# A change to a kernel

A Trainium2 kernel in raw Bass. Each change is traced through the code before it is run; then its result is given, and at the end why.

## The inputs

From the reference program:

~~~python
kernel_name = 'mk_lm_tower_d1_tok_ids1024_r4_df337a'
~~~

The reference program's inputs, by name, type and shape:

~~~text
x: int32 [8, 512]
L0_tok_weight: float32 [8000, 256]
L0_attn_w_aq: float32 [256, 8, 128]
L0_attn_w_ak: float32 [256, 8, 128]
L0_attn_w_av: float32 [256, 8, 128]
L0_attn_w_ao: float32 [8, 128, 256]
L0_ffn_Wr: float32 [256, 8]
L0_ffn_W1: float32 [8, 256, 1024]
L0_ffn_b1: float32 [8, 1024]
L0_ffn_W2: float32 [8, 1024, 256]
L0_ffn_b2: float32 [8, 256]
~~~

## The kernel

This version passes the check below. Parts that the changes do not touch are left out, as marked.

~~~python
import concourse.bass as bass
from concourse import mybir
from concourse.alu_op_type import AluOpType as ALU
from contextlib import ExitStack
F32 = mybir.dt.float32
F32R = mybir.dt.float32r
BF16 = mybir.dt.bfloat16
I32 = mybir.dt.int32
ACT = mybir.ActivationFunctionType
AX = mybir.AxisListType
P = 128
B, T, M = 8, 512, 256
H, D = 8, 128
VOCAB = 8000
N = B * T
TB = T // P
KT = M // P
NB = N // P
E, DI, TOPK = 8, 1024, 1024
EPS = 1e-5
ROWS = [(3, 0, 0, 0), (2, 1, 0, 512), (0, 1, 384, 896), (1, 0, 0, 1024)]
P_COL = {ib: col for ib, _, _, col in ROWS}
ROW_AT = {ib: k for k, (ib, _, _, _) in enumerate(ROWS)}
P_COLS = sum((ib + 1) * P for ib in range(TB))
PT_COL = {0: 0, 1: 512, 2: 896, 3: 1152}
# ... lines 26 to 32 stand in the diff
            return ctx.enter_context(nc.sbuf_tensor(name, shape, dt))
        def sem(name):
            return ctx.enter_context(nc.semaphore(name))
        w_qkv = {k: [sb(f"w{k}_{p}", [P, KT, H * D], F32R) for p in ("hi", "lo")] for k in "qkv"}
        w_o = [sb(f"wo_{p}", [P, H, M], F32R) for p in ("hi", "lo")]
# ... lines 38 to 43 left out
        xn = h2
# ... lines 45 to 51 left out
        xT = [sb(f"xT_{p}", [P, KT, T], F32R) for p in ("hi", "lo")]
# ... lines 53 to 64 left out
        bank = [ctx.enter_context(nc.psum_tensor(f"bank{i}", [P, 512], F32)) for i in range(8)]
        proj_ps, s_ps, r_ps = bank[0:2], bank[2:4], bank[6:8]
# ... lines 67 to 73 left out
        s = {n: sem(n) for n in names} | shared
        block = ctx.enter_context(nc.Block())
        def after(eng, name, count):
            if isinstance(count, int) and count <= 0:
                return
            eng.wait_ge(s[name], count)
# ... lines 80 to 93 left out
        def _(sp):
            sp.dma_start(ids[:], a["ids"][0]).then_inc(s["ids_in"], 16)
            sp.dma_start(wraw["q"], wsrc["q"]).then_inc(s["wq_in"], 16)
            sp.dma_start(ident[:], a["ident"][:, :]).then_inc(s["tables_in"], 16)
            sp.dma_start(mask_f, a["mask"][:, :]).then_inc(s["tables_in"], 16)
            sp.dma_start(rope_t[:], a["rope"][:, :, :]).then_inc(s["tables_in"], 16)
            sp.wait_ge(s["emb_in"], 16 * TB)
            for k in "kv":
                sp.dma_start(wraw[k], wsrc[k]).then_inc(s[f"w{k}_in"], 16)
            sp.dma_start(wraw_o, a["wo"].rearrange("h d m -> d h m")).then_inc(s["wo_in"], 16)
            sp.dma_start(wr[:], a["wr"].rearrange("(t p) e -> p t e", p=P))\
                .then_inc(s["wr_in"], 16)
            def store_h2(b):
                after(sp, "r_evac", b + 1)
                sp.dma_start(out_b[:, bass.ds(b * TB, TB), :], h2[:]).then_inc(s["h2_out"], 16)
            def store_x2(b):
                after(sp, "x2_ready", TB * (b + 1))
                sp.dma_start(rows_b[:, bass.ds(b * TB, TB), 0:M], x2[:, bass.ds(b * TB, TB), :])\
                    .then_inc(s["x2_out"], 16)
            def body(b, slots, ok):
# ... lines 114 to 117 left out
                sp.dma_start(emb_res[:], emb[:]).then_inc(s["res_in"], 16)
                if len(slots) == H:
                    sp.dma_start(ids[:], a["ids"][b + 1]).then_inc(s["ids_in"], 16)
# ... lines 121 to 125 left out
        def _(pool):
# ... lines 127 to 153 left out
            def norm(b, h, ks):
                alone(pool)
                for k in ks:
                    ib, _, _, col = ROWS[k]
                    pr = prob[:, h % 2, col:col + (ib + 1) * P]
                    nc.gpsimd.tensor_scalar(pr, pr, row_inv[:, h % 2, k:k + 1], 1.0,
                                            ALU.mult, ALU.mult).then_inc(s["norm_done"], 1)
            def add(b, h, x):
# ... lines 162 to 171 left out
                nc.gpsimd.tensor_tensor(cos[:], cos[:], sin[:], ALU.add).then_inc(s[f"{x}_add"], 1)
            def low(b, h, x):
# ... lines 174 to 176 left out
                nc.gpsimd.tensor_tensor(out[1][:, h % 2, :], cos[:], out[0][:, h % 2, :].bitcast(F32),
                                        ALU.subtract).then_inc(s[f"{x}_lo"], 1)
# ... lines 179 to 205 left out
        def _(act):
            def hi_of(out, in_, name):
                nc.scalar.activation(out, in_, ACT.Copy).then_inc(s[name], 1)
# ... lines 209 to 244 left out
            def scaled(out, in_, rstd_of, shift_of, tb):
                return nc.scalar.activation(out, in_, ACT.Identity, bias=shift_of[:, tb:tb + 1],
                                            scale=rstd_of[:, tb:tb + 1])
            def normalise(b):
                after(act, "shift_done", b)
                after(act, "h2_out", 16 * (b - 1))
                after(act, "xt_tr", KT * b)
                for tb in range(TB):
                    last = scaled(xn[:, tb, :], emb[:, tb, :], rstd, shift, tb)
                last.then_inc(s["xn_ready"], 1)
            def normalise2(b):
# ... lines 256 to 258 left out
                for tb in range(TB):
                    scaled(x2[:, b * TB + tb, :], h2[:, tb, :], rstd2, shift2, tb)\
                        .then_inc(s["x2_ready"], 1)
            def v_high(b, h, i):
# ... lines 263 to 265 left out
                hi_of(v[0][:, t, :], proj_ps[i][:], "v_hi")
            for k in "qk":
                act.wait_ge(s[f"w{k}_in"], 16)
                hi_of(w_qkv[k][0][:], wraw[k], "w_hi")
            xt(0)
            act.wait_ge(s["wv_in"], 16)
            hi_of(w_qkv["v"][0][:], wraw["v"], "w_hi")
            def body(b, slots, ok):
                for h in slots:
                    n = b * H + h
                    live = ok(h) and h < H
                    if live:
                        swap(b, h)
                    if h == 5 and not (isinstance(b, int) and b == 0):
# ... lines 280 to 285 stand in the diff
                        after(act, "o_done", n - 3 + 1)
                        after(act, "out_done", n - 3)
                        hi_of(oT[0][:], o_ps[:], "o_hi")
                    if ok(h - 2):
                        t_high(b, h - 2, 0)
# ... lines 291 to 297 left out
                    if isinstance(b, int) and b == 0 and h == 0:
                        act.wait_ge(s["wo_in"], 16)
                        hi_of(w_o[0][:], wraw_o, "w_hi")
# ... lines 301 to 310 left out
        def _(dve):
            def low_of(out, in_, hi, name):
                nc.vector.tensor_tensor(out, in_, hi.bitcast(F32), ALU.subtract)\
                    .then_inc(s[name], 1)
            def stats_of(b, blocks):
                after(dve, "emb_in", (b + 1) * 16 * TB)
                for tb in blocks:
                    nc.vector.bn_stats(stats[:, tb, :], emb[:, tb, :]).then_inc(s["stats_done"], 1)
# ... lines 319 to 330 left out
            def shift_of(b):
                after(dve, "rstd_done", b + 1)
                after(dve, "xn_ready", b)
                nc.vector.scalar_tensor_tensor(shift[:], mean_var[:, :, 0], -1.0, rstd[:],
                                               ALU.mult, ALU.mult).then_inc(s["shift_done"], 1)
# ... lines 336 to 393 left out
            def shift2_of(b):
                after(dve, "rstd2_done", b + 1)
                after(dve, "x2_ready", TB * b)
                nc.vector.scalar_tensor_tensor(shift2[:], mean_var2[:, :, 0], -1.0, rstd2[:],
                                               ALU.mult, ALU.mult).then_inc(s["shift2_done"], 1)
# ... lines 399 to 403 left out
            def side_work(b, h, more, half):
                blocks = range(2 * half, 2 * half + 2)
# ... lines 406 to 421 left out
            def body(b, slots, ok):
                for h in slots:
# ... lines 424 to 444 left out
                    if ok(h - 3):
                        after(dve, "o_hi", n - 3 + 1)
                        low_of(oT[1][:], o_ps[:], oT[0][:], "o_lo")
                    if ok(h - 2):
                        t_low(b, h - 2, 0)
                    if live:
                        for i, t in enumerate(V_SLOT[h]):
                            after(dve, "v_hi", 2 * TB * b + t + 1)
                            low_of(v[1][:, t, :], proj_ps[i][:], v[0][:, t, :], "v_lo")
                    if isinstance(b, int) and b == 0 and h == 1:
                        after(dve, "w_hi", 4)
                        low_of(w_o[1][:], wraw_o, w_o[0][:], "w_lo")
# ... lines 457 to 465 left out
                    if h == 2 and ok(h - 3):
                        evacuate(b - 1)
                    if ok(h - 2):
                        t_low(b, h - 2, 1)
                        t_low(b, h - 2, 2)
# ... lines 471 to 476 stand in the diff
        def _(pe):
            PARTS = [(0, 0), (0, 1), (1, 0)]
            def products(out, pairs, start=True, stop=True):
                todo = [(l[i], r[j]) for l, r in pairs for i, j in PARTS]
                for c, (l, r) in enumerate(todo):
# ... lines 482 to 484 left out
            def xt(b):
                after(pe, "xn_ready", b + 1)
                for kt in range(KT):
                    after(pe, "k_rope" if kt else "q_swap", b * H)
                    for tb in range(TB):
                        last = nc.tensor.transpose(proj_ps[kt][:, tb * P:(tb + 1) * P],
                                                   xn[:, tb, kt * P:(kt + 1) * P], ident[:])
                    last.then_inc(s["xt_tr"], 1)
            def project(b, h, x):
                n = b * H + h
                ps = proj_ps[0 if x == "q" else 1]
                if h == 0:
                    after(pe, "xt_lo", KT * (b + 1))
# ... lines 498 to 503 left out
                products(ps[:], [([w[:, kt, h * D:(h + 1) * D] for w in w_qkv[x]],
                                  [t[:, kt, :] for t in xT]) for kt in range(KT)])\
                    .then_inc(s[f"{x}_proj"], 1)
            def values(b, h, i):
# ... lines 508 to 510 left out
                products(proj_ps[i][:], [([t[:, kt, jb * P:(jb + 1) * P] for t in xT],
                                          [w[:, kt, g * 512:(g + 1) * 512] for w in w_qkv["v"]])
                                         for kt in range(KT)]).then_inc(s["v_proj"], 1)
# ... lines 514 to 604 left out
                    if ok(h - 2):
                        turn(b, h - 2, 2)
            batches(pe, body)
LIST_A = 32
CH = TOPK // P
# ... lines 610 to 616 stand in the diff
            return ctx.enter_context(nc.sbuf_tensor(name, shape, dt))
        def ps(name, shape=(P, 512)):
            return ctx.enter_context(nc.psum_tensor(name, list(shape), F32))
        NG = NB // TB
        EB = NB // 16
        top, total_e = sb("r_top", [P, NB]), sb("r_total", [P, NB])
        logit = sb("r_logit", [P, NB, E])
        stats, mean_var = sb("r_stats", [P, TB, 6]), sb("r_mean_var", [P, TB, 2])
        rstd, neg_half = sb("r_rstd", [P, TB]), sb("r_neg_half", [P, TB])
        groups_f, groups = sb("groups_f", [P, 2, P]), sb("groups", [P, 3, P], BF16)
        expert_i, expert_f = sb("expert_i", [P, E, P // E], I32), sb("expert_f", [P, P])
        own_i, own_f = sb("own_i", [P, 1], I32), sb("own_f", [P, 1])
        x2_flat = x2[:].rearrange("p b m -> p (b m)")
# ... lines 630 to 660 left out
        place = sb("place", [P, E, NB], I32)
        place_a, place_b = sb("place_a", [P, E, NB], I32), sb("place_b", [P, E, NB], I32)
        at_a, at_b = sb("at_a", [P, E, NB], BF16), sb("at_b", [P, E, NB], BF16)
        iota_i = sb("iota_i", [P, LIST_A], I32)
        iota32 = sb("iota32", [P, LIST_A], BF16)
        blk_i = sb("blk_i", [P, NB], I32)
        blk_no = sb("blk_no", [P, NB], BF16)
        tok_i = sb("tok_i", [P, 1], I32)
        tok_no = sb("tok_no", [P, 1])
        hot_a = sb("hot_a", [P, NB, LIST_A], BF16)
        hot_b = sb("hot_b", [P, NB, 3, LIST_A], BF16)
        list_tok = sb("list_tok", [LIST_A, LIST_A])
        list_f = sb("list_f", [LIST_A, LIST_A])
        tokens = [sb(f"tokens{e}", [P, CH], I32) for e in range(E)]
        raw1, raw2 = sb("raw1", [P, KT, DI]), sb("raw2", [P, DT, M])
        w1 = [[sb(f"w1_{i}{p}", [P, KT, DI], F32R) for p in ("hi", "lo")] for i in range(2)]
        w2 = [[sb(f"w2_{i}{p}", [P, DT, M], F32R) for p in ("hi", "lo")] for i in range(2)]
        b1_rows = sb("b1_rows", [E * DT, P])
        b1 = sb("b1", [P, E * DT])
        b1_e = [sb(f"b1_e{i}", [P, DT]) for i in range(2)]
        b2 = from_x2(E * M).rearrange("p (e m) -> p e m", m=M)
        got = [from_x2(CH * ROW).rearrange("p (c m) -> p c m", m=ROW) for i in range(2)]
        gate = [sb(f"gate{i}", [P, CH]) for i in range(2)]
        xT = [[sb(f"e_xT{i}{p}", [P, KT, TOPK], F32R) for p in ("hi", "lo")] for i in range(2)]
        hid = sb("hid", [P, 2, HALF])
        hT = [sb(f"hT_{p}", [P, 4, HALF], F32R) for p in ("hi", "lo")]
        y = [sb(f"y{i}", [P, TB, M]) for i in range(2)]
# ... lines 688 to 700 stand in the diff
        block = ctx.enter_context(nc.Block())
        def after(eng, name, count):
            if isinstance(count, int) and count <= 0:
                return
            eng.wait_ge(s[name], count)
        def alone(eng):
            eng.sem_inc(s["e_apart"], 1)
        last_ps = [*y_ps[1], x_ps, l_ps]
        STEPS = 2 * DT
        RING = 4
        LAG = 2
        def experts(eng, body):
            for e in range(E):
                body(e, e % 2, e + 1 < E, e + 2 < E)
        wide_iota = iota32[:].unsqueeze(1).to_broadcast([P, NB, LIST_A])
        def spread(x, e):
            return x[:, bass.ds(e, 1), :].rearrange("p o b -> p (o b)").unsqueeze(2)\
                .to_broadcast([P, NB, LIST_A])
        first_x_ps = [x_ps, up_ps[1]]
        def hT_at(part, e, t):
            if e == E - 1 and t >= DT + RING:
                return xT[0][part][:].rearrange("p k (h n) -> p (k h) n", n=HALF)[:, t - DT - RING, :]
            return hT[part][:, t % RING, :]
        @block.sync
        def _(sp):
            def load(e):
                after(sp, "w_lo2", 2 * e)
                sp.dma_start(raw1[:], a["w1"][e].rearrange("(t p) n -> p t n", p=P))\
                    .then_inc(s["raw_in"], 16)
                sp.dma_start(raw2[:], a["w2"][e].rearrange("(t p) m -> p t m", p=P))\
                    .then_inc(s["raw_in"], 16)
            sp.dma_start(groups_f[:], a["groups"][:, :, :]).then_inc(s["c_in"], 16)
            sp.dma_start(b1_rows[:], a["b1"].rearrange("e (t p) -> (e t) p", p=P))\
                .then_inc(s["c_in"], 16)
            load(0)
# ... lines 736 to 742 stand in the diff
            sp.wait_ge(s["x2_out"], 16 * B)
            sp.dma_start(b2, a["b2"].rearrange("(o e) m -> o e m", o=1).to_broadcast([P, E, M]))\
                .then_inc(s["b2_in"], 16)
            experts(sp, lambda e, i, more, more2: load(e + 1) if more else None)
            for half in range(2):
                sp.wait_ge(s[f"added{half}"], 16 * TB * E)
        @block.gpsimd
        def _(pool):
            nc.gpsimd.memset(neg_half[:], -0.5).then_inc(s["r_const"], 1)
            nc.gpsimd.iota(expert_i[:], [[1, E], [0, P // E]], base=0, channel_multiplier=0)\
                .then_inc(s["c_const"], 1)
            nc.gpsimd.iota(tok_i[:], [[1, 1]], base=0, channel_multiplier=1)\
                .then_inc(s["c_const"], 1)
            pool.wait_ge(s["r_const"], 1)
            pool.wait_ge(s["r_aggr"], 1)
            nc.gpsimd.tensor_scalar(rstd[:], mean_var[:, :, 1], EPS, None, ALU.add)\
                .then_inc(s["r_eps"], 1)
            pool.wait_ge(s["r_eps"], 1)
            nc.gpsimd.tensor_tensor(rstd[:], rstd[:], neg_half[:], ALU.pow)\
                .then_inc(s["r_rstd"], 1)
            nc.gpsimd.iota(iota_i[:], [[1, LIST_A]], base=0, channel_multiplier=0)\
                .then_inc(s["c_const"], 1)
            nc.gpsimd.iota(blk_i[:], [[1, NB]], base=0, channel_multiplier=0)\
                .then_inc(s["c_const"], 1)
            nc.gpsimd.memset(all_ones[:], 1.0).then_inc(s["c_const"], 1)
            nc.gpsimd.memset(count_act[:, 1:2], 2.0 * P).then_inc(s["c_const"], 1)
            for c, bits in ((cand, BITS[0]), (cand_low, BITS[1])):
                for k in range(3):
                    first = (k + 1) * 4.0 ** (bits // 2 - 1)
                    nc.gpsimd.memset(c[:, k:k + 1], first if k < 2 else 1.0 - 2.0 * first)\
                        .then_inc(s["c_const"], 1)
            for r, delta in enumerate(DELTAS):
                nc.gpsimd.memset(move[:, r, 0:2], delta).then_inc(s["c_const"], 1)
                nc.gpsimd.memset(move[:, r, 2:3], -2.0 * delta).then_inc(s["c_const"], 1)
                last = r + 1 in (SWITCH, ITERATIONS)
                change = delta if last else delta - DELTAS[r + 1]
# ... lines 779 to 784 stand in the diff
                after(pool, "gate_ready", e - 1)
                alone(pool)
                for c in range(CH):
                    pool.indirect_dma_start(got[i][:, c, :], None, a["rows"][:, :],
                                            bass.IndirectOffsetOnAxis(tokens[e][:, c:c + 1], 0))\
                        .then_inc(s[f"rows_in{c // TB}{i}"], 16)
            def add(e, i, half):
                u = 2 * e + half
# ... lines 793 to 795 left out
                for c in range(TB):
                    nc.gpsimd.tensor_scalar(y[half][:, c, :], y[half][:, c, :],
                                            gate[i][:, TB * half + c:TB * half + c + 1], 1.0,
                                            ALU.mult, ALU.mult).then_inc(s["y_gated"], 1)
                if half == 0:
                    for k in range(2):
                        after(pool, f"added{k}", 16 * TB * e)
                for c in range(TB):
                    after(pool, "y_gated", TB * u + c + 1)
                    alone(pool)
                    pool.indirect_dma_start(a["out"][:, :],
                                            bass.IndirectOffsetOnAxis(
                                                tokens[e][:, TB * half + c:TB * half + c + 1], 0),
                                            y[half][:, c, :], None, compute_op=ALU.add)\
                        .then_inc(s[f"added{half}"], 16)
            pool.wait_ge(s["score_out"], 16)
            pool.wait_ge(s["h2_out"], 16 * B)
            pool.wait_ge(s["x2_out"], 16 * B)
            gather(0, 0)
            gather(1, 1)
            def body(e, i, more, more2):
                if e > 0:
                    add(e - 1, 1 - i, 1)
                if more2:
                    gather(e + 2, i)
                add(e, i, 0)
            experts(pool, body)
            for c in range(TB):
                pool.wait_ge(s["last_gated"], c + 1)
                alone(pool)
                pool.indirect_dma_start(a["out"][:, :],
                                        bass.IndirectOffsetOnAxis(
                                            tokens[E - 1][:, TB + c:TB + c + 1], 0),
                                        y[1][:, c, :], None, compute_op=ALU.add)\
                    .then_inc(s["added1"], 16)
        @block.vector
        def _(dve):
            step = [0]
            def chained(ins):
# ... lines 835 to 855 stand in the diff
            for tb in range(TB):
# ... lines 857 to 870 stand in the diff
                    nc.vector.tensor_scalar(own_i[:], tok_i[:], 4, None, ALU.logical_shift_right)
                    nc.vector.tensor_copy(tok_no[:], tok_i[:])
                    chained(nc.vector.tensor_copy(expert_f[:],
                                                  expert_i[:].rearrange("p e j -> p (e j)")))
                    chained(nc.vector.tensor_copy(own_f[:], own_i[:]))
                    chained(nc.vector.tensor_scalar(expert_f[:], expert_f[:], own_f[:, 0:1], None,
                                                    ALU.is_equal))
                    nc.vector.tensor_copy(groups[:, 0, :], expert_f[:])
                    nc.vector.tensor_scalar(groups[:, 2, :], expert_f[:], 0.5, None, ALU.mult)
                    nc.vector.tensor_tensor(groups[:, 1, :], expert_f[:], groups_f[:, 1, :], ALU.mult)\
                        .then_inc(s["c_groups"], 1)
                if g == 3:
                    dve.wait_ge(s["b1_tr"], 1)
                    nc.vector.tensor_copy(b1[:], x_ps[:, 0:E * DT]).then_inc(s["b1_ready"], 1)
                if g == 4:
# ... lines 886 to 906 stand in the diff
            def search_step(ins):
                at[0] += 1
                ins.then_inc(s["s_step"], 1)
            search_step(nc.vector.tensor_scalar(bits_hi[:], bits, 16, None, ALU.logical_shift_right))
            dve.wait_ge(s["s_step"], at[0])
            search_step(nc.vector.tensor_copy(key[:], bits_hi[:]))
            ready = [at[0]]
            def counts(r):
                c = cand_low if r == SWITCH else cand
                dve.wait_ge(s["s_step"], at[0])
                with nc.allow_low_precision(reason="counts up to 256 are exact in bfloat16"):
                    for k in range(2):
                        last = nc.vector.tensor_scalar(hits[:, k, :], key[:], c[:, k:k + 1], None,
                                                       ALU.is_ge, ALU.add,
                                                       accum_out=count_bf[:, k:k + 1])
                last.then_inc(s["counted"], 1)
                if r == 0:
                    nc.vector.tensor_scalar(bits_lo[:], bits, 0xffff, None, ALU.bitwise_and)\
                        .then_inc(s["low_bits"], 1)
                search_step(nc.vector.tensor_tensor(base3[:], c[:], back[:, r, :], ALU.add))
                dve.wait_ge(s["totalled"], r + 1)
                search_step(nc.vector.tensor_scalar(enough[:], l_ps[:, 0:3], float(TOPK), None,
                                                    ALU.is_ge, ALU.add, accum_out=steps[:]))
                dve.wait_ge(s["s_step"], at[0])
            for r in range(ITERATIONS):
                counts(r)
                if r + 1 in (SWITCH, ITERATIONS):
                    found = chosen_hi if r + 1 == SWITCH else least
                    search_step(nc.vector.tensor_tensor(found[:], steps[:], base3[:, 0:1], ALU.add))
                    dve.wait_ge(s["s_step"], at[0])
                    if r + 1 == SWITCH:
                        dve.wait_ge(s["key_parts"], 2)
                        search_step(nc.vector.tensor_scalar(chosen_hi[:], chosen_hi[:], 65536.0, None,
                                                            ALU.mult))
                        dve.wait_ge(s["s_step"], at[0])
# ... lines 942 to 948 left out
            dve.wait_ge(s["s_step"], at[0])
            assert ready == SEARCH_AT
            dve.wait_ge(s["x2_out"], 16 * B)
# ... lines 952 to 958 left out
            mark(equal, ALU.is_equal, 1).then_inc(s["counted"], 1)
            dve.wait_ge(s["counted"], ITERATIONS + 1)
# ... lines 961 to 963 left out
            dve.wait_ge(s["ranked"], 1)
# ... lines 965 to 971 left out
            nc.vector.tensor_tensor(rank[:].rearrange("p c t -> p (c t)"), before_a, before_e, ALU.add)\
                .then_inc(s["marked"], 1)
            def places(e0, e1):
# ... lines 975 to 983 left out
                nc.vector.tensor_copy(at_a[:, e0:e1, :], place_a[:, e0:e1, :])\
                    .then_inc(s["placed"], 1)
            dve.wait_ge(s["turned"], 2)
            places(0, 1)
            dve.wait_ge(s["placed"], 1)
            chain0 = 0
            def one_hots(e):
# ... lines 991 to 1001 left out
                nc.vector.tensor_tensor(hot_b[:, :, 2, :], hot_b[:, :, 0, :],
                                        blk_no[:].unsqueeze(2).to_broadcast([P, NB, LIST_A]),
                                        ALU.mult).then_inc(s["hot_ready"], 1)
            def write_list(e, i):
                after(dve, "listed", e + 1)
                nc.vector.tensor_copy(list_tok[:], l_ps[0:LIST_A, 0:LIST_A]).then_inc(s["l_chain"], 1)
# ... lines 1008 to 1020 left out
            def split_weights(e, i, which):
                raw, w = ((raw1, w1), (raw2, w2))[which]
                after(dve, "w_hi2", 2 * (e - 1) + which + 1)
                low(w[i][1][:], raw[:], w[i][0][:], "w_lo2")
            def first_bias(e, i):
                after(dve, "b1_ready", e + 1)
                after(dve, "h_hi", STEPS * (e - 1))
                nc.vector.tensor_scalar(b1_e[i][:], b1[:, bass.ds(e * DT, DT)], 1.0, None, ALU.mult)\
                    .then_inc(s["b1_ready"], 1)
            def gates(e, i):
# ... lines 1031 to 1033 left out
                nc.vector.tensor_scalar(gate[i][:],
                                        got[i][:, :, bass.ds(e + M, 1)].rearrange("p c o -> p (c o)"),
                                        1.0, None, ALU.mult).then_inc(s["gate_ready"], 1)
            def xt_low(e, i, f):
                g, kt = divmod(f, 2)
# ... lines 1039 to 1042 left out
            def results(e, half):
                u = 2 * e + half
                after(dve, "down_done", DT * (u + 1))
                dve.wait_ge(s["b2_in"], 16)
# ... lines 1047 to 1057 left out
            dve.wait_ge(s["placed"], 2)
# ... lines 1059 to 1090 left out
            after(dve, "added1", 16 * TB * (E - 1))
            for c in range(TB):
                dve.wait_ge(s["last_down"], c + 1)
                nc.vector.tensor_tensor(y[1][:, c, :], last_ps[c][:, 0:M], b2[:, E - 1, :], ALU.add)\
                    .then_inc(s["last_b2"], 1)
                dve.wait_ge(s["last_b2"], c + 1)
                nc.vector.tensor_scalar(y[1][:, c, :], y[1][:, c, :], gate[1][:, TB + c:TB + c + 1], None,
                                        ALU.mult).then_inc(s["last_gated"], 1)
        @block.scalar
        def _(act):
            def hi_of(out, in_, name):
                nc.scalar.activation(out, in_, ACT.Copy).then_inc(s[name], 1)
            def split_weights(e, i, which):
                raw, w = ((raw1, w1), (raw2, w2))[which]
                after(act, "raw_in", 32 * (e + 1))
                after(act, "down_done", STEPS * (e - 1))
                hi_of(w[i][0][:], raw[:], "w_hi2")
            def xt_high(e, i, f):
                g, kt = divmod(f, 2)
                after(act, "e_xt_tr", 4 * e + f + 1)
                after(act, "up_done", STEPS * (e - 1))
                src = first_x_ps[kt] if e == 0 and g == 0 else x_ps
                hi_of(xT[i][0][:, kt, g * HALF:(g + 1) * HALF], src[:], "e_xt_hi")
            def first_high(which, half):
                raw, w = ((raw1, w1), (raw2, w2))[which]
                n = (KT, DT)[which] // 2
                rows = slice(half * n, (half + 1) * n)
                act.wait_ge(s["raw_in"], 32)
# ... lines 1119 to 1129 stand in the diff
                    if u >= 2:
                        act.wait_ge(s["r_logits_done"], u - 1)
                    nc.scalar.activation(r_lT[u % 2], r_lT_ps[u % 2], ACT.Copy)\
# ... lines 1133 to 1140 stand in the diff
            for r in range(ITERATIONS):
                c = cand_low if r == SWITCH else cand
                act.wait_ge(s["s_step"], SEARCH_AT[r])
                with nc.allow_low_precision(reason="sums of 256 signs are exact in bfloat16"):
                    nc.scalar.activation(signs[:], key[:], ACT.Sign, bias=c[:, 2:3], scale=2.0,
                                         accum_out=count_act[:, 0:1]).then_inc(s["act_counted"], 1)
                if r == 0:
                    nc.scalar.activation(key_hi[:], bits_hi[:], ACT.Copy, scale=65536.0)\
                        .then_inc(s["key_parts"], 1)
                if r == 1:
                    act.wait_ge(s["low_bits"], 1)
                    nc.scalar.activation(key_lo[:], bits_lo[:], ACT.Copy).then_inc(s["key_parts"], 1)
            nc.scalar.activation(gelu_first[:], neg_half[:, 0:1], ACT.Gelu)
            act.wait_ge(s["l_chain"], 1)
            nc.scalar.activation(hot_b[:, :, 1, :], hot_b[:, :, 0, :], ACT.Copy, scale=tok_no[:, 0:1])\
                .then_inc(s["hot_b0"], 1)
            for f in range(2):
                xt_high(0, 0, f)
            def body(e, i, more, more2):
                after(act, "b1_ready", e + 2)
                for t in range(STEPS):
# ... lines 1162 to 1166 left out
                    bias = b1_e[i][:, t % DT:t % DT + 1]
                    after(act, "up_done", k + 1)
                    after(act, "h_lo", k - 1)
                    nc.scalar.activation(hid[:, t % 2, :], up_ps[t % 2][:], ACT.Gelu, bias=bias)
                    if e < E - 1 or t < DT + RING:
                        after(act, "down_done", k - (RING - 1))
                    nc.scalar.activation(hT_at(0, e, t), up_ps[t % 2][:], ACT.Gelu,
# ... lines 1174 to 1179 left out
        def _(pe):
            PARTS = [(0, 0), (0, 1), (1, 0)]
            def turn_score():
                for c in range(2):
                    last = nc.tensor.transpose(x_ps[:, c * P:(c + 1) * P],
                                               score[:].rearrange("p e (b c) -> p c (e b)", c=2)[:, c, :],
                                               ident[:])
                last.then_inc(s["turned"], 1)
# ... lines 1188 to 1200 stand in the diff
                                                       ident[:])
                        last.then_inc(s["r_tr"], 1)
                if 1 <= g <= NG:
# ... lines 1204 to 1228 stand in the diff
                pe.wait_ge(s["act_counted"], r + 1)
                for n in range(2):
                    nc.tensor.matmul(l_ps[:, 2:3], groups[:, 2, :], count_act[:, n:n + 1],
                                     start=n == 0, stop=n == 1)
                pe.wait_ge(s["counted"], r + 1)
                total(0, 2).then_inc(s["totalled"], 1)
            pe.wait_ge(s["counted"], ITERATIONS + 1)
            for k, terms in enumerate([((0, 0), (1, 1)), ((1, 0), (1, 1))]):
                for n, (which, col) in enumerate(terms):
                    last = nc.tensor.matmul(l_ps[:, 4 + k:5 + k], groups[:, which, :],
                                            count_bf[:, col:col + 1], start=n == 0, stop=n == 1)
            last.then_inc(s["ranked"], 1)
            pe.wait_ge(s["marked"], 1)
            for c in range(2):
                last = nc.tensor.transpose(x_ps[:, c * P:(c + 1) * P], rank[:, c, :], ident[:])
            last.then_inc(s["turned"], 1)
            def write_list(e):
                after(pe, "hot_ready", e + 1)
                after(pe, "tok_ready", e)
                for t in range(NB):
                    last = nc.tensor.matmul(l_ps[0:LIST_A, 0:2 * LIST_A], hot_a[:, t, :],
                                            hot_b[:, t, 1:3, :].rearrange("p k b -> p (k b)"),
                                            start=t == 0, stop=t == NB - 1)
                last.then_inc(s["listed"], 1)
            def turn(e, i, f):
                g, kt = divmod(f, 2)
# ... lines 1255 to 1258 left out
                out = first_x_ps[kt] if first else x_ps
                for c in range(TB):
                    last = nc.tensor.transpose(out[:, c * P:(c + 1) * P],
                                               got[i][:, TB * g + c, kt * P:(kt + 1) * P], ident[:])
                last.then_inc(s["e_xt_tr"], 1)
            def up(e, i, t):
                k = e * STEPS + t
                half, dt = divmod(t, DT)
# ... lines 1267 to 1276 left out
            def down(e, i, t):
                k = e * STEPS + t
                half, dt = divmod(t, DT)
# ... lines 1280 to 1290 left out
            pe.wait_ge(s["hot_b0"], 1)
# ... lines 1292 to 1295 left out
            def body(e, i, more, more2):
                for t in range(STEPS):
# ... lines 1298 to 1303 left out
                    if e == E - 1 and t >= DT + LAG:
# ... lines 1305 to 1316 left out
            e = E - 1
            after(pe, "y_b2", e * 4)
            for c in range(TB):
                for dt in range(DT):
                    t = DT + dt
                    if c == 0:
                        after(pe, "h_lo", e * STEPS + t + 1)
                    for n, (x, z) in enumerate(PARTS):
                        last = nc.tensor.matmul(last_ps[c][:, 0:M],
                                                hT_at(x, e, t)[:, c * P:(c + 1) * P], w2[1][z][:, dt, :],
                                                start=dt == 0 and n == 0,
                                                stop=dt == DT - 1 and n == 2)
                last.then_inc(s["last_down"], 1)
def build(nc, a):
    ctx = ExitStack()
    with ctx:
        def sb(name, shape):
            return ctx.enter_context(nc.sbuf_tensor(name, shape, F32))
# ... lines 1335 to 1345 stand in the diff
    import concourse.bacc as bacc
    from concourse.bass_utils import run_bass_kernel_spmd
    half = D // 2
    freqs = np.power(np.float32(10000.0), -np.arange(half, dtype=np.float32) / np.float32(half))
    angles = np.arange(T, dtype=np.float32)[None, :] * freqs[:, None].astype(np.float32)
# ... lines 1351 to 1353 left out
    later = i[None, :] > i[:, None]
    same = i[None, :] // NB == i[:, None] // NB
    arrays = {
# ... lines 1357 to 1360 left out
        "wr": L0_ffn_Wr, "w1": L0_ffn_W1, "b1": L0_ffn_b1, "w2": L0_ffn_W2, "b2": L0_ffn_b2,
        "rope": rope.astype(np.float32), "ident": np.eye(P, dtype=np.float32),
        "mask": np.where(later, np.float32(1e30), np.float32(0)),
        "groups": np.stack([same, same & later], 1).astype(np.float32),
# ... lines 1365 to 1370 left out
    a["rows"] = nc.dram_tensor("routed_rows", (N, ROW), F32, kind="Internal").ap()
# ... lines 1372 to 1374 left out
~~~

## The check

Each version is built for the chip and then run in the instruction-level simulator with its race detector on. The run must end, and the outputs must be finite and agree with the reference within bounds. A version can fail by a data race, a semaphore race, a deadlock, NaN or inf, wrong values, a read of memory that it has not written, or a refusal by the build. The simulator fills memory that was never written with NaN and refuses most reads of bytes that still belong to an earlier tile.

## Change 1, to the kernel above

~~~diff
--- before.py
+++ after.py
@@ -26,7 +26,7 @@
 T_FILLS = [([(2, 2), (2, 3), (3, 3)], 896), ([(0, 0), (0, 1), (0, 2), (0, 3)], 0),
            ([(1, 1), (1, 2), (1, 3)], 512)]
 V_SLOT = {0: [0, 1], 1: [2], 2: [3], 3: [4], 4: [5], 5: [6], 6: [7], 7: []}
-def build_attention(nc, a, ident, h2, x2, wr, shared):
+def build_attention(nc, a, ident, h2, x2, wr, wr_pair, shared):
     ctx = ExitStack()
     with ctx:
         def sb(name, shape, dt=F32):
@@ -280,6 +280,9 @@
                         normalise2(b - 1)
                     if len(slots) == H and h == 7:
                         normalise(b + 1)
+                    if h == 10:
+                        act.wait_ge(s["wr_in"], 16)
+                        hi_of(wr_pair[:, :, 0:E], wr[:], "wr_hi")
                     if ok(h - 1):
                         exp(b, h - 1, 0)
                     if ok(h - 3):
@@ -471,6 +474,8 @@
                     if h == 3 and not (isinstance(b, int) and b == 0):
                         aggregate2(b - 1)
                     if h == 10:
+                        after(dve, "wr_hi", 1)
+                        low_of(wr_pair[:, :, E:2 * E], wr[:], wr_pair[:, :, 0:E], "wr_lo")
                         evacuate(b)
             batches(dve, body)
         @block.tensor
@@ -610,7 +615,7 @@
 HALF = 512
 DT = DI // P
 ROW = M + E
-def build_middle(nc, a, ident, h2, x2, wr, score, score_rows, shared):
+def build_middle(nc, a, ident, h2, x2, wr_pair, score, score_rows, shared):
     ctx = ExitStack()
     with ctx:
         def sb(name, shape, dt=F32):
@@ -688,13 +693,14 @@
         up_ps = [ps("up0"), ps("up1")]
         y_ps = [[ps("y00"), ps("y01")], [ps("y10"), ps("y11")]]
         x_ps, l_ps = ps("x_ps"), ps("l_ps")
-        r_xT = [y[i][:].rearrange("p (k t) m -> p k (t m)", k=KT) for i in range(2)]
-        r_lT = [hid[0:E, i, :] for i in range(2)]
+        r_xT = [[xT[1][part][:, :, i * HALF:(i + 1) * HALF] for part in range(2)] for i in range(2)]
+        r_lT = [hid[0:2 * E, i, :] for i in range(2)]
         r_x_ps = y_ps
-        r_lT_ps = [up_ps[i][0:E, :] for i in range(2)]
-        r_l_ps = l_ps[:, 0:NB * E].rearrange("p (b e) -> p b e", e=E)
-        names = """r_tr r_copy0 r_copy1 r_logitsT r_lT r_logits_done r_step r_exp r_score r_const r_aggr r_eps
-            r_rstd c_in b2_in c_const c_step c_groups s_step counted act_counted key_parts low_bits totalled marked ranked turned b1_tr b1_ready placed hot_b0
+        r_lT_ps = [up_ps[i][0:2 * E, :] for i in range(2)]
+        r_l_ps = l_ps[:].rearrange("p (b k e) -> p b k e", k=2, e=E)
+        EARLY_G = 5
+        names = """r_tr r_hi r_low r_logitsT r_lT r_logits_done r_step r_exp r_score r_const r_aggr r_eps
+            r_rstd c_in b2_in c_const c_step c_groups r_joined s_step counted act_counted key_parts low_bits totalled marked ranked turned b1_tr b1_ready placed hot_b0
             w_hi0 raw_in w_hi2 w_lo2 up_done down_done h_hi h_lo e_xt_tr e_xt_hi e_xt_lo hot_ready listed
             tok_ready rows_in00 rows_in01 rows_in10 rows_in11 gate_ready y_b2 y_gated last_down last_b2 last_gated added0 added1 l_chain e_apart""".split()
         s = {n: ctx.enter_context(nc.semaphore(n)) for n in names} | shared
@@ -736,7 +742,7 @@
             sp.wait_ge(s["x2_ready"], NB)
             sp.dma_start(a["rows"].rearrange("(b p) m -> p b m", p=P)[:, NB - TB:NB, 0:M],
                          x2[:, NB - TB:NB, :]).then_inc(s["x2_out"], 16)
-            sp.wait_ge(s["r_score"], 2)
+            sp.wait_ge(s["r_score"], 4)
             sp.dma_start(a["rows"].rearrange("(b p) m -> p b m", p=P)[:, :, M:ROW],
                          score_rows[:]).then_inc(s["score_out"], 16)
             sp.wait_ge(s["r_tr"], 2 * NG)
@@ -779,6 +785,18 @@
                 for k in range(3):
                     nc.gpsimd.memset(back[:, r, k:k + 1], change * (6.0 if k == 2 else -(k + 1.0)))\
                         .then_inc(s["c_const"], 1)
+            def first_low(which, half):
+                raw, w = ((raw1, w1), (raw2, w2))[which]
+                n = (KT, DT)[which] // 2
+                rows = slice(half * n, (half + 1) * n)
+                pool.wait_ge(s["w_hi0"], 2 * which + half + 1)
+                last = nc.gpsimd.tensor_tensor(w[0][1][:, rows, :], raw[:, rows, :],
+                                               w[0][0][:, rows, :].bitcast(F32), ALU.subtract)
+                if half:
+                    last.then_inc(s["w_lo2"], 1)
+            for which in range(2):
+                for half in range(2):
+                    first_low(which, half)
             def gather(e, i):
                 after(pool, "tok_ready", e + 1)
                 after(pool, "e_xt_tr", 4 * (e - 1))
@@ -835,21 +853,37 @@
                 step[0] += 1
                 ins.then_inc(s["c_step"], 1)
                 dve.wait_ge(s["c_step"], step[0])
-            def copy_half(g):
-                dve.wait_ge(s["r_tr"], 2 * g + 2)
-                if g >= 2:
-                    dve.wait_ge(s["r_logitsT"], g - 1)
-                nc.vector.tensor_copy(r_xT[g % 2][:, 1, :], r_x_ps[g % 2][1][:])\
-                    .then_inc(s["r_copy1"], 1)
-            def first_low(which, half):
-                raw, w = ((raw1, w1), (raw2, w2))[which]
-                n = (KT, DT)[which] // 2
-                rows = slice(half * n, (half + 1) * n)
-                dve.wait_ge(s["w_hi0"], 2 * which + half + 1)
-                last = nc.vector.tensor_tensor(w[0][1][:, rows, :], raw[:, rows, :],
-                                               w[0][0][:, rows, :].bitcast(F32), ALU.subtract)
-                if half:
-                    last.then_inc(s["w_lo2"], 1)
+            def router_low(g):
+                for kt in range(KT):
+                    dve.wait_ge(s["r_hi"], KT * g + kt + 1)
+                    nc.vector.tensor_tensor(r_xT[g % 2][1][:, kt, :], r_x_ps[g % 2][kt][:],
+                                            r_xT[g % 2][0][:, kt, :].bitcast(F32), ALU.subtract)\
+                        .then_inc(s["r_low"], 1)
+            def join(g):
+                dve.wait_ge(s["r_logits_done"], g + 1)
+                blocks = slice(TB * g, TB * (g + 1))
+                nc.vector.tensor_copy(logit[:, blocks, :], r_l_ps[:, blocks, 0, :])\
+                    .then_inc(s["r_joined"], 1)
+                dve.wait_ge(s["r_joined"], 2 * g + 1)
+                nc.vector.tensor_tensor(logit[:, blocks, :], logit[:, blocks, :], r_l_ps[:, blocks, 1, :],
+                                        ALU.add).then_inc(s["r_joined"], 1)
+            def below_top(blocks):
+                n = blocks.stop - blocks.start
+                dve.wait_ge(s["r_joined"], 2 * blocks.stop // TB)
+                chained(nc.vector.tensor_reduce(top[:, blocks], logit[:, blocks, :], AX.X, ALU.max))
+                nc.vector.tensor_tensor(logit[:, blocks, :], logit[:, blocks, :],
+                                        top[:, blocks].unsqueeze(2).to_broadcast([P, n, E]),
+                                        ALU.subtract).then_inc(s["r_exp"], 1)
+            def scores_of(blocks):
+                n = blocks.stop - blocks.start
+                chained(nc.vector.tensor_reduce(total_e[:, blocks], logit[:, blocks, :], AX.X, ALU.add))
+                chained(nc.vector.reciprocal(total_e[:, blocks], total_e[:, blocks]))
+                share = total_e[:, blocks].unsqueeze(2).to_broadcast([P, n, E])
+                nc.vector.tensor_tensor(score[:, :, blocks].rearrange("p e b -> p b e"),
+                                        logit[:, blocks, :], share, ALU.mult).then_inc(s["r_score"], 1)
+                nc.vector.tensor_tensor(score_rows[:, blocks, :], logit[:, blocks, :], share, ALU.mult)\
+                    .then_inc(s["r_score"], 1)
+            sooner, later = slice(0, TB * EARLY_G), slice(TB * EARLY_G, NB)
             for tb in range(TB):
                 last = nc.vector.bn_stats(stats[:, tb, :], h2[:, tb, :])
             chained(last)
@@ -857,14 +891,16 @@
                 last = nc.vector.bn_aggr(mean_var[:, tb, :], stats[:, tb, :])
             last.then_inc(s["r_aggr"], 1)
             for g in range(2):
-                copy_half(g)
+                router_low(g)
             dve.wait_ge(s["r_rstd"], 1)
             for tb in range(TB):
                 nc.vector.tensor_scalar(x2[:, NB - TB + tb, :], h2[:, tb, :], mean_var[:, tb, 0:1],
                                         rstd[:, tb:tb + 1], ALU.subtract, ALU.mult)\
                     .then_inc(s["x2_ready"], 1)
             for g in range(2, NG):
-                copy_half(g)
+                router_low(g)
+                if g >= 3:
+                    join(g - 3)
                 if g == 2:
                     dve.wait_ge(s["c_in"], 32)
                     dve.wait_ge(s["c_const"], 2)
@@ -886,21 +922,16 @@
                     dve.wait_ge(s["c_const"], 12 + 5 * ITERATIONS)
                     nc.vector.tensor_copy(iota32[:], iota_i[:])
                     chained(nc.vector.tensor_copy(blk_no[:], blk_i[:]))
-                if g >= 4:
-                    first_low((g - 4) // 2, g % 2)
-            dve.wait_ge(s["r_logits_done"], NG)
-            chained(nc.vector.tensor_reduce(top[:], r_l_ps, AX.X, ALU.max))
-            nc.vector.tensor_tensor(logit[:], r_l_ps, top[:].unsqueeze(2).to_broadcast([P, NB, E]),
-                                    ALU.subtract).then_inc(s["r_exp"], 1)
-            dve.wait_ge(s["r_exp"], 2)
-            chained(nc.vector.tensor_reduce(total_e[:], logit[:], AX.X, ALU.add))
-            chained(nc.vector.reciprocal(total_e[:], total_e[:]))
-            nc.vector.tensor_tensor(score[:].rearrange("p e b -> p b e"), logit[:],
-                                    total_e[:].unsqueeze(2).to_broadcast([P, NB, E]), ALU.mult)\
-                .then_inc(s["r_score"], 1)
-            nc.vector.tensor_tensor(score_rows[:], logit[:],
-                                    total_e[:].unsqueeze(2).to_broadcast([P, NB, E]), ALU.mult)\
-                .then_inc(s["r_score"], 1)
+                if g == NG - 1:
+                    below_top(sooner)
+                    join(g - 2)
+                    dve.wait_ge(s["r_exp"], 2)
+                    scores_of(sooner)
+                    join(g - 1)
+                    join(g)
+                    below_top(later)
+            dve.wait_ge(s["r_exp"], 4)
+            scores_of(later)
             dve.wait_ge(s["turned"], 1)
             bits = x_ps[:, 0:2 * P].bitcast(I32)
             at = [0]
@@ -1119,11 +1150,15 @@
                 hi_of(w[0][0][:, rows, :], raw[:, rows, :], "w_hi0")
             for g in range(NG + 1):
                 if g < NG:
-                    act.wait_ge(s["r_tr"], 2 * g + 1)
                     if g >= 2:
                         act.wait_ge(s["r_logitsT"], g - 1)
-                    nc.scalar.activation(r_xT[g % 2][:, 0, :], r_x_ps[g % 2][0][:], ACT.Copy)\
-                        .then_inc(s["r_copy0"], 1)
+                    for kt in range(KT):
+                        act.wait_ge(s["r_tr"], KT * g + kt + 1)
+                        hi_of(r_xT[g % 2][0][:, kt, :], r_x_ps[g % 2][kt][:], "r_hi")
+                if g == NG:
+                    act.wait_ge(s["r_exp"], 1)
+                    nc.scalar.activation(logit[:, 0:TB * EARLY_G, :], logit[:, 0:TB * EARLY_G, :], ACT.Exp)\
+                        .then_inc(s["r_exp"], 1)
                 if g >= 1:
                     u = g - 1
                     act.wait_ge(s["r_logitsT"], u + 1)
@@ -1133,8 +1168,9 @@
                         .then_inc(s["r_lT"], 1)
                 if 3 <= g < 7:
                     first_high((g - 3) // 2, (g - 3) % 2)
-            act.wait_ge(s["r_exp"], 1)
-            nc.scalar.activation(logit[:], logit[:], ACT.Exp).then_inc(s["r_exp"], 1)
+            act.wait_ge(s["r_exp"], 3)
+            nc.scalar.activation(logit[:, TB * EARLY_G:NB, :], logit[:, TB * EARLY_G:NB, :], ACT.Exp)\
+                .then_inc(s["r_exp"], 1)
             act.wait_ge(s["r_const"], 1)
             act.wait_ge(s["c_const"], 12 + 5 * ITERATIONS)
             nc.scalar.activation(sign_first[:], neg_half[:, 0:1], ACT.Sign)
@@ -1188,13 +1224,12 @@
             def total(which, n):
                 return nc.tensor.matmul(l_ps[:, 0:n], groups[:, which, :], count_bf[:, 0:n],
                                         start=True, stop=True)
-            pe.wait_ge(s["wr_in"], 16)
             for g in range(NG + 2):
                 if g < NG:
                     pe.wait_ge(s["x2_ready"], TB * (g + 1))
                     for kt in range(KT):
                         if g >= 2:
-                            pe.wait_ge(s[f"r_copy{kt}"], g - 1)
+                            pe.wait_ge(s["r_low"], KT * (g - 2) + kt + 1)
                         for tb in range(TB):
                             last = nc.tensor.transpose(r_x_ps[g % 2][kt][:, tb * P:(tb + 1) * P],
                                                        x2[:, TB * g + tb, kt * P:(kt + 1) * P],
@@ -1204,25 +1239,29 @@
                     u = g - 1
                     if u >= 2:
                         pe.wait_ge(s["r_lT"], u - 1)
-                    for kt in range(KT):
-                        pe.wait_ge(s[f"r_copy{kt}"], u + 1)
-                        last = nc.tensor.matmul(r_lT_ps[u % 2], wr[:, kt, :], r_xT[u % 2][:, kt, :],
-                                                start=kt == 0, stop=kt == KT - 1)
+                    if u == 0:
+                        pe.wait_ge(s["wr_lo"], 1)
+                    for part in range(2):
+                        for kt in range(KT):
+                            pe.wait_ge(s[("r_hi", "r_low")[part]], KT * u + kt + 1)
+                            last = nc.tensor.matmul(r_lT_ps[u % 2], wr_pair[:, kt, :],
+                                                    r_xT[u % 2][part][:, kt, :],
+                                                    start=part + kt == 0, stop=part + kt == KT)
                     last.then_inc(s["r_logitsT"], 1)
                 if g >= 2:
                     u = g - 2
                     pe.wait_ge(s["r_lT"], u + 1)
                     for tb in range(TB):
-                        last = nc.tensor.transpose(r_l_ps[:, TB * u + tb, :],
-                                                   r_lT[u % 2][:, tb * P:(tb + 1) * P],
-                                                   ident[0:E, 0:E])
+                        last = nc.tensor.transpose(
+                            r_l_ps[:, TB * u + tb].rearrange("p k e -> p (k e)"),
+                            r_lT[u % 2][:, tb * P:(tb + 1) * P], ident[0:2 * E, 0:2 * E])
                     last.then_inc(s["r_logits_done"], 1)
                 if g == 3:
                     pe.wait_ge(s["c_in"], 32)
                     nc.tensor.transpose(x_ps[:, 0:E * DT], b1_rows[:], ident[0:E * DT, 0:E * DT])\
                         .then_inc(s["b1_tr"], 1)
             pe.wait_ge(s["b1_ready"], 1)
-            pe.wait_ge(s["r_score"], 1)
+            pe.wait_ge(s["r_score"], 3)
             turn_score()
             pe.wait_ge(s["c_groups"], 1)
             for r in range(ITERATIONS):
@@ -1335,11 +1374,12 @@
         score, score_rows = sb("score", [P, E, NB]), sb("score_rows", [P, NB, E])
         ident = sb("ident", [P, P])
         shared = {n: ctx.enter_context(nc.semaphore(n))
-                  for n in "wr_in x2_ready h2_out x2_out score_out".split()}
+                  for n in "wr_in wr_hi wr_lo x2_ready h2_out x2_out score_out".split()}
         with (nc.sbuf_tensor("x2", [P, NB, M], F32) as x2, nc.sbuf_tensor("h2", [P, TB, M], F32) as h2,
-              nc.sbuf_tensor("wr", [P, KT, E], F32) as wr):
-            build_attention(nc, a, ident, h2, x2, wr, shared)
-            build_middle(nc, a, ident, h2, x2, wr, score, score_rows, shared)
+              nc.sbuf_tensor("wr", [P, KT, E], F32) as wr,
+              nc.sbuf_tensor("wr_pair", [P, KT, 2 * E], F32R) as wr_pair):
+            build_attention(nc, a, ident, h2, x2, wr, wr_pair, shared)
+            build_middle(nc, a, ident, h2, x2, wr_pair, score, score_rows, shared)
 def kernel(x, L0_tok_weight, L0_attn_w_aq, L0_attn_w_ak, L0_attn_w_av, L0_attn_w_ao,
            L0_ffn_Wr, L0_ffn_W1, L0_ffn_b1, L0_ffn_W2, L0_ffn_b2):
     import numpy as np
~~~

### Trace

1. The diff, in order.
 - Attention gains `wr_pair`, [P, KT, 16] F32R. At h == 10, ACT writes the high half (`wr_hi`) and DVE the low half (`wr_lo`).
 - `r_xT` moves from `y` to halves of `xT[1]` hi/lo. `r_lT` and `r_lT_ps` become 16 rows. `r_l_ps` views all of bank `l_ps` as (32, 2, 8).
 - Semaphores `r_hi`, `r_low` and `r_joined` appear. `r_copy0/1` disappear.
 - SP waits for `r_score` 4.
 - `first_low` moves from DVE to Pool.
 - DVE gains `router_low`, `join`, `below_top` and `scores_of`, with a split at block 20.
 - ACT makes both high parts and runs Exp in two pieces.
 - PE runs four router matmuls per group and 16-row transposes, and waits for `r_score` 3.
 - The builder allocates and passes `wr_pair`.

2. Who writes `wr_pair` before PE reads it? ACT waits `wr_in` 16 and writes columns 0:8 with `wr_hi`. DVE waits `wr_hi` 1, subtracts, and increments `wr_lo`. PE waits `wr_lo` 1 at u == 0, which covers both halves. The h == 10 branch is the drain slot, where DVE's `evacuate(b)` already sits, and nothing here waits on a later ACT instruction. The buffer adds 2*16*4 = 128 bytes per partition. Closed.

3. Shapes and operands. The stationary operand is `wr_pair[:, kt, :]`, 128 x 16, and the moving one is 128 x 512. The output is 16 x 512 fp32, one bank. Sums part + kt run 0, 1, 1, 2, so start is only on the first matmul and stop only on the last, KT = 2. The transpose takes [16, 128] with a 16 x 16 identity into 16 columns, and 32*16 = 512 fills the bank. Each DVE subtraction or join add has at most one PSUM input. Pool's `first_low` has SBUF operands only. Nothing is refused on the printed lines.

4. `r_xT` reuse. At g = 2, ACT waits `r_logitsT` 1, so the matmuls on slot 0 are complete. DVE writes the low part after `r_hi` 5 and 6, so it inherits that wait. PE rewrites `r_x_ps[0][0]` at g = 2 after `r_low` 1 and `[0][1]` after `r_low` 2; each follows ACT's read too. At g = 7 the waits are `r_logitsT` 6 and `r_low` 11, 12. ACT on bank kt = 1 beside DVE on bank kt = 0 uses different banks. Sound.

5. Could the removal of `first_low` from DVE lose an order on `w_lo2`? Pool waits `w_hi0` 1 to 4 and increments after each second half, giving 2. `load(1)` waits `w_lo2` 2; ACT's split for e = 1 waits `raw_in` 64; DVE's low waits `w_hi2`. DVE's first increment therefore follows Pool's second. The constants DVE needs (`c_const`) are issued by Pool before these waits.

6. Score counters. DVE's `below_top(sooner)` waits `r_joined` 2*20//4 = 10, which is joins 0 to 4, and makes `r_exp` 1. ACT at g = 8 makes 2, DVE after waiting 2 makes 3, ACT after 3 makes 4. `r_score` runs 1, 2 (sooner), 3, 4 (later). PE at 3 has both `score` writes, and SP at 4 has both row writes. Early Exp touches blocks 0 to 19 while joins 5 and up touch 20 to 31. No ambiguity.

7. Does the early Exp block the pipeline? ACT at g = 8 waits `r_exp` 1. DVE gets there after `router_low(7)` and `join(4)`, which needs `r_logits_done` 5, from PE's iteration 6. `join(6)` needs PE's iteration 8, which waits `r_lT` 7, made by ACT at g = 7. `join(7)` needs `r_lT` 8, made by ACT after the early Exp. No cycle.

8. Does DVE now read `l_ps` while PE still writes it? Previously DVE waited `r_logits_done` NG before its first read. Now `join(g)` waits only `dve.wait_ge(s["r_logits_done"], g + 1)`. At DVE g = 3, after `router_low(3)`, `join(0)` needs 1, and reads blocks 0:4, columns 0 to 63 of `l_ps`. PE in iteration 3 has issued the transposes of group 3, which allow `r_hi` 7 and 8. It then needs `r_low` up to 6 for u = 2, and `r_lT` 2, and transposes u = 1 into columns 64 to 127 of the same bank. All partitions are named on both sides.

9. Is there a wait back from DVE to PE? PE's waits are `x2_ready`, `r_low`, `r_hi`, `r_lT` and `r_logits_done`'s producers; none is `r_joined`. `r_low` 5 and 6 were made at DVE g = 2, before `join(0)`. `r_lT` 2 comes from ACT, which waits only `r_logitsT` and the slot waits. So `join(0)` and the u = 1 transposes are unordered.

10. A middle and a late trip. At DVE g = 5, `join(2)` reads columns 128 to 191; PE's transposes for u = 3 need `r_lT` 4 and `r_low` up to 10, made before or beside it, so the pair is again free. At g = 7, `join(5)` needs 6, while PE's u = 6 transposes need `r_lT` 7 and `r_low` 16, both already obtainable. Again unordered. Only `join(7)` comes after the last transpose.

11. Do disjoint columns save it? The bytes differ, but the Trainium skill's PSUM page says a TensorE write and a VectorE read in one bank and quadrant at once raise a collision, disjoint columns included, and asks for semaphores by bank. These transposes cover all four quadrants of `l_ps`. The same-engine order of PE gives nothing against DVE.

12. Weighing. Weight split, slot reuse, counters and progress close. The open place is `join` against the next groups' transposes in bank `l_ps`, repeated over several groups. The overlap depends on timing, though the missing order does not. The forecast is a PSUM bank conflict, with some chance that the actual timing or a byte-level check lets it through.

Verdict before the run: it fails with a data race (chance of passing: 36 in 100).

### Result

The version failed with a data race.

~~~text
PsumBankConflict: PSUM bank conflict (core 0): DVE READ(l_ps) and the earlier PE WRITE(l_ps) both use PSUM bank 7, partitions 0-31, and nothing orders them: the earlier instruction is PE instruction #4212 and engine DVE is only synchronized with PE instructions through #4204.
Prior Instruction I-13917 :  PE Matmult out=[dt.float32@l_ps_set+112:[[512, 128], [1, 16]]] in=[dt.float32@ident_set:[[128, 16], [1, 16]], dt.float32@hid_set+896:[[1024, 16], [1, 128]]] start_tensor_calc=True stop_tensor_calc=True is_transpose=True tile_size=(32, 128) tile_position=(0, 0)  update:S[r_logits_done]++1
Current Instruction I-12112 : DVE TensorCopy wait:S[r_logits_done]>=1 out=[dt.float32@r_logit_set:[[256, 128], [1, 32]]] in=[dt.float32@l_ps_set:[[512, 128], [16, 4], [1, 8]]]  update:S[r_joined]++1
~~~

## Trying a fix

Steps 8 and 9 found it. The prior write at `l_ps_set+112` is block 7, group 1's last transpose (#4212); DVE's read is `join(0)`, synchronized through #4204 by `r_logits_done` 1. PE needs a `r_joined` wait before every later group, not just this one.

~~~diff
--- before.py
+++ after.py
@@ -1252,4 +1252,6 @@
                     u = g - 2
                     pe.wait_ge(s["r_lT"], u + 1)
+                    if u:
+                        pe.wait_ge(s["r_joined"], 2 * u)
                     for tb in range(TB):
                         last = nc.tensor.transpose(
~~~

Each join adds 2, so `2 * u` makes PE wait for both reads of `join(u - 1)`, while `join(u)` still waits for group u. The risk is a cycle: `join(0)` precedes DVE's `b1_tr` wait, `join(5)` precedes its `r_exp` wait, and ACT's last `r_lT` needs only `r_exp` 1 and earlier groups. No cycle appears. A hidden fault in `first_low` on Pool or in numerical accuracy remains possible. Chance of passing: 86 in 100.

The patched version passed the check.

The run confirms that ordering by bank closes the fault and that no cycle or hidden fault shows in the simulator; the patched version was not run on a chip. It cures the fault and keeps every part of the change, giving up PE's freedom to run ahead of the previous join. Two readings are off. "synchronized through #4204 by `r_logits_done` 1": that count is group 0's, before group 3's `r_tr`, to which `router_low(3)` already ties DVE. "needs only `r_exp` 1 and earlier groups": `r_logitsT` 8 is group 7's own.

## Why change 1 failed

The deciding rule, order by bank and quadrant rather than by address, comes from the message and from the Trainium skill's PSUM page. That page says colliding reads mostly return wrong data. Before the change, `dve.wait_ge(s["r_logits_done"], NG)` stood ahead of the first read of `r_l_ps`, after the last router write. A chip would be harmed whenever write and read overlap in time.

The trace in hindsight. Steps 8 and 9 decided it, with step 11 supplying the bank rule.

Step 9 has two incomplete lists. "PE's waits are `x2_ready`, `r_low`, `r_hi`, `r_lT`": PE also waits `wr_lo` at u = 0 and `c_in` at g = 3. ACT "waits only `r_logitsT` and the slot waits": it also waits `r_tr`. Neither adds an order after `join(0)`, so the finding stands.

The first run confirms the missing order for u = 1. The later pairs of step 10 follow from the code and were not reported; the patched version orders them too. Its pass bears out what steps 2 to 7 closed. Step 12's doubt about a byte-level check is settled: for two engines in PSUM, as here, this checker works by bank and quadrant.

To carry over. When a single late read of a PSUM bank is split into early reads per group, check that each read is ordered with the matrix engine's writes for the following groups in the same bank and quadrant, even at disjoint columns.
